# A change to a kernel

A Trainium2 kernel in raw Bass. Each change is traced through the code before it is run; then its result is given, and at the end why.

## The inputs

From the reference program:

~~~python
kernel_name = 'mk_gnn_ffn_d1_gnn_r8_4c4149'
~~~

The reference program's inputs, by name, type and shape:

~~~text
x: float32 [6250, 256]
src: int32 [100000]
dst: int32 [100000]
edge_weight1: float32 [100000, 1]
L0_gnn_mW1: float32 [513, 256]
L0_gnn_mb1: float32 [256]
L0_gnn_ln_g: float32 [256]
L0_gnn_ln_b: float32 [256]
L0_gnn_mW2: float32 [256, 256]
L0_gnn_mb2: float32 [256]
L0_gnn_uW1: float32 [512, 256]
L0_gnn_ub1: float32 [256]
L0_gnn_uW2: float32 [256, 256]
L0_gnn_ub2: float32 [256]
L0_ffn_router_w: float32 [8, 256]
L0_ffn_w1: float32 [8, 256, 256]
L0_ffn_b1: float32 [8, 256]
L0_ffn_w2: float32 [8, 256, 256]
L0_ffn_b2: float32 [8, 256]
~~~

## The kernel

This version passes the check below. Parts that the changes do not touch are left out, as marked.

~~~python
from contextlib import ExitStack
import concourse.bass as bass
from concourse import mybir
F32 = mybir.dt.float32
F32R = mybir.dt.float32r
BF16 = mybir.dt.bfloat16
I32 = mybir.dt.int32
U32 = mybir.dt.uint32
ALU = mybir.AluOpType
ACT = mybir.ActivationFunctionType
AX_X = mybir.AxisListType.X
ds = bass.ds
P = 128
D = 256
KC = D // P
# ... lines 16 to 19 left out
BIN = P - 2
BINS = -(-NODES // BIN)
# ... lines 22 to 25 left out
PIECE = 4
LINE = 1024
PIECES = (EC + PIECE * BINS) // PIECE
PACK = 2 * PIECE
LOOSE = P // 2 * (PIECE - 1)
PACKS = LOOSE // PACK
TILES = (EP * EC + (PIECE + 2 * (PACK - 1) + P - 1) * BINS) // P
GROUPS = -(-TILES // 2)
TILES = 2 * GROUPS
RING = 8
AHEAD = RING // 4
TABLE_P = P
TABLE_C = -(-TILES // TABLE_P)
SLOTS = TILES * P
WORDS = 4
FIRSTS = BINS * P * PIECE
# ... lines 42 to 45 left out
ROWS = BINS * BIN
XROW = D + 4
MOE_SHIFT = 8
MOE_TILE = 1 << MOE_SHIFT
MOE_TILES = (2 * NODES - EXPERTS) // MOE_TILE + EXPERTS
REGION = NODES + MOE_TILE
BATCH = 5
# ... lines 53 to 57 left out
def hold(engine, semaphore, value):
    engine.wait_ge(semaphore, value)
    engine.nop(nofuse=True)
# ... lines 61 to 64 left out
def gnn_ffn(nc, t, out):
    with ExitStack() as whole:
        whole.enter_context(nc.allow_non_contiguous_dma("small transposed parameters"))
        node_rows = whole.enter_context(nc.sbuf_tensor("node_rows", [P, BINS, XROW], F32))
        dram = {
            "b_rows": nc.dram_tensor("b_rows", (BINS * BIN, D), F32).ap(),
            "u_rows": nc.dram_tensor("u_rows", (BINS * BIN, D), F32).ap(),
            "xh_rows": nc.dram_tensor("xh_rows", (BINS * BIN, D), F32).ap(),
            "sorted_edges": nc.dram_tensor("sorted_edges", (SLOTS + FIRSTS + P * LINE, WORDS), F32).ap(),
            "edge_words": nc.dram_tensor("edge_words", (WORDS - 1, TILES, P), F32).ap(),
            "tile_bins": nc.dram_tensor("tile_bins", (TABLE_P * TABLE_C,), I32).ap(),
        }
        ident = whole.enter_context(nc.sbuf_tensor("ident", [P, P], F32))
        with ExitStack() as edges:
            kept = {
# ... lines 80 to 87 stand in the diff
            messages(nc, dram, node_rows, ident, kept, used)
        dram["by_expert"] = nc.dram_tensor("by_expert", (EXPERTS * (REGION + MOE_TILE), XROW), F32).ap()
        dram["y_rows"] = nc.dram_tensor("y_rows", (2 * ROWS + 2 * EXPERTS * MOE_TILE, D), F32).ap()
        with ExitStack() as rest:
            def sb(name, shape, dt=F32):
                return rest.enter_context(nc.sbuf_tensor(name, shape, dt))
# ... lines 94 to 97 left out
            with ExitStack() as weights:
                w = {"hi": [], "lo": [], "raw": [], "in": weights.enter_context(nc.semaphore("expert_weights_in"))}
# ... lines 100 to 109 left out
def nodes_and_sort(nc, t, dram, node_rows, ident, kept):
    a_hi, a_lo, slots = kept["a_hi"], kept["a_lo"], kept["slots"]
    with ExitStack() as ctx:
        def sb(name, shape, dt=F32):
            return ctx.enter_context(nc.sbuf_tensor(name, shape, dt))
        used = []
        def sem(name):
            used.append(ctx.enter_context(nc.semaphore(name)))
            return used[-1]
        def psum(name):
            return ctx.enter_context(nc.psum_tensor(name, [P, 512], F32))
# ... lines 121 to 126 left out
        before = sb("before", [P, P])
        ones = sb("ones", [P, P])
        w1a = sb("w1a", [P, KC, D])
        w1b = sb("w1b", [P, KC, D])
        u1a = sb("u1a", [P, KC, D])
# ... lines 132 to 143 left out
        ht = sb("ht", [P, 2, KC, BIN])
        u_out = sb("u_out", [P, 2, D])
        xh_out = sb("xh_out", [P, 2, D])
        with ExitStack() as early:
            w2 = early.enter_context(nc.sbuf_tensor("w2", [P, KC, D], F32))
        b_out = sb("b_out", [P, 2, D])
        at = [kept["a_at"]]
        def early_sb(name, shape, dt=F32):
            size = 2 if dt is BF16 else 4
            for n in shape[1:]:
                size *= n
# ... lines 155 to 160 stand in the diff
        wc_hi = early_sb("wc_hi", [1, D], F32R)
        wc_lo = early_sb("wc_lo", [1, D], F32R)
        at[0] = kept["a_at"] + 8192
# ... lines 164 to 212 left out
        at[0] = pay_at
# ... lines 214 to 229 left out
        at[0] = pay_at
# ... lines 231 to 233 left out
        banks = ctx.enter_context(nc.psum_tensor("banks", [P, 6 * 512], F32))
        ps_t = [banks[:, k * 512:k * 512 + KC * BIN] for k in range(2)]
        ps_a = [banks[:, (2 + k) * 512:(2 + k) * 512 + D] for k in range(2)]
        ps_b = [banks[:, (4 + k) * 512:(4 + k) * 512 + D] for k in range(2)]
        ps_u = [banks[:, (4 + k) * 512 + D:(5 + k) * 512] for k in range(2)]
# ... lines 239 to 241 left out
        ps_s = [ps_n, ps_c]
# ... lines 243 to 271 left out
        pay_part = sem("pay_part")
        pay_ready = sem("pay_ready")
        placing = sem("placing")
        place_ready = sem("place_ready")
        scattered = sem("scattered")
        filled = sem("filled")
        cleared = sem("cleared")
        loose_in = sem("loose_in")
        pack_consts = sem("pack_consts")
        loose_copied = sem("loose_copied")
        packing = sem("packing")
# ... lines 283 to 290 stand in the diff
        table_out = sem("table_out")
# ... lines 292 to 295 left out
        w2_split = sem("w2_split")
# ... lines 297 to 299 left out
        rstd_ready = sem("rstd_ready")
# ... lines 301 to 306 stand in the diff
        xh_part = sem("xh_part")
        outs_ready = sem("outs_ready")
        outs_stored = [sem("outs_stored0"), sem("outs_stored1")]
        block = ctx.enter_context(nc.Block())
# ... lines 311 to 324 left out
        def pairs_of(x, p, k):
# ... lines 326 to 331 stand in the diff
        by_piece = dram["sorted_edges"].rearrange("(r e) w -> r (e w)", e=PIECE)
        by_pack = dram["sorted_edges"].rearrange("(r e) w -> r (e w)", e=PACK)
        @block.sync
        def _(sp):
# ... lines 336 to 343 left out
                         t["x"][0:(BINS - 1) * BIN, :].rearrange("(b p) f -> p b f", p=BIN)).then_inc(x_in, 16)
# ... lines 345 to 352 stand in the diff
            sp.wait_ge(wc_ready, 1)
            for table, row in ((a_hi, wc_hi), (a_lo, wc_lo)):
# ... lines 355 to 358 left out
            for i in range(BINS):
                k = i % 2
                sp.wait_ge(outs_ready, 3 * i + 3)
                for buf, name in ((b_out, "b_rows"), (u_out, "u_rows"), (xh_out, "xh_rows")):
                    sp.dma_start(dram[name][i * BIN:(i + 1) * BIN, :], buf[0:BIN, k, :]).then_inc(outs_stored[k], 16)
# ... lines 364 to 370 left out
                sp.dma_start(by_tile[0:n, b, :], dram["sorted_edges"][b * P * P:(b * P + n) * P, :]
                             .rearrange("(t p) w -> t (p w)", p=P)).then_inc(by_tile_in[b], 16)
# ... lines 373 to 384 left out
        def _(pool):
# ... lines 386 to 393 left out
            nc.gpsimd.iota(blank_no[:], [[0, BINS], [-1, PIECE]], base=PIECE, channel_multiplier=0,
                           allow_small_or_imprecise_dtypes=True).then_inc(pool_consts, 1)
            nc.gpsimd.iota(blank_hi[:], [[P, BINS], [0, PIECE]], base=2 * LINE * 8, channel_multiplier=0,
                           allow_small_or_imprecise_dtypes=True).then_inc(pool_consts, 1)
            nc.gpsimd.iota(piece_no[:], [[1, PIECES]], base=0, channel_multiplier=0,
                           allow_small_or_imprecise_dtypes=True).then_inc(pool_consts, 1)
            nc.gpsimd.iota(row_at[:], [[1, 1]], base=SLOTS // PIECE, channel_multiplier=1,
                           allow_small_or_imprecise_dtypes=True).then_inc(pool_consts, 1)
            nc.gpsimd.iota(blank_at[:], [[1, PIECES]], base=(SLOTS + FIRSTS) // PIECE, channel_multiplier=LINE // PIECE,
                           allow_small_or_imprecise_dtypes=True).then_inc(pool_consts, 1)
# ... lines 404 to 407 left out
            nc.gpsimd.affine_select(out=before[:], in_=before[:], compare_op=ALU.is_ge, fill=0.0, base=-1,
                                    pattern=[[1, P]], channel_multiplier=-1).then_inc(masks_cut, 1)
            nc.gpsimd.affine_select(out=ident[:], in_=ident[:], compare_op=ALU.not_equal, fill=1.0, base=0,
                                    pattern=[[-1, P]], channel_multiplier=1).then_inc(masks_cut, 1)
# ... lines 412 to 418 stand in the diff
                scatter(n)
# ... lines 420 to 424 left out
            nc.gpsimd.iota(pos[:], [[1, LOOSE]], base=1, channel_multiplier=0,
                           allow_small_or_imprecise_dtypes=True).then_inc(pack_consts, 1)
            nc.gpsimd.memset(none[:], -1.0).then_inc(pack_consts, 1)
            nc.gpsimd.iota(pack_far[:], [[1, PACKS]], base=(SLOTS + FIRSTS) // PACK, channel_multiplier=PACKS,
                           allow_small_or_imprecise_dtypes=True).then_inc(pack_consts, 1)
            pool.wait_ge(pack_ready, 1)
            for n in range(PACKS):
                nc.gpsimd.indirect_dma_start(
                    by_pack, bass.IndirectOffsetOnAxis(ap=pack_place[:, n:n + 1], axis=0),
                    packed[:, n * PACK:(n + 1) * PACK, :].rearrange("h e w -> h (e w)"), None).then_inc(scattered, 16)
# ... lines 435 to 445 left out
        def _(act):
# ... lines 447 to 484 left out
            nc.scalar.activation(by_word[:, :, :, 1], row_int[:], ACT.Copy, bias=-1.0).then_inc(pay_ready, 1)
            act.wait_ge(fields, 2)
            nc.scalar.activation(by_word[:, :, :, 0], dst_int[:], ACT.Copy).then_inc(pay_ready, 1)
            act.wait_ge(pay_part, 1)
            nc.scalar.nop().then_inc(pay_ready, 1)
            def turned(i):
# ... lines 491 to 494 left out
                nc.scalar.activation(ht[:, k], ps_t[k].rearrange("p (c n) -> p c n", c=KC), ACT.Copy
                                     ).then_inc(ht_ready, 1)
            turned(0)
            for i in range(BINS):
# ... lines 499 to 505 stand in the diff
                                 ).then_inc(loose_copied, 1)
            act.wait_ge(xh_part, BINS)
            nc.scalar.activation(node_rows[:].rearrange("p b f -> p (b f)"), zero[:].broadcast_to([P, BINS * XROW]),
                                 ACT.Copy)
            for b in range(1, BLOCKS, 2):
# ... lines 511 to 517 stand in the diff
            pe.wait_ge(masks_cut, 3)
            pe.wait_ge(split_ready, 4)
            for c, (mask, of) in enumerate(((before, whole), (ones, whole), (low_half, rest), (ones, rest))):
                mm = pe.matmul(ps_n[:, c * BINS:(c + 1) * BINS], mask[:], of[:], start=True, stop=True)
            mm.then_inc(summed, 1)
# ... lines 523 to 529 left out
            mm.then_inc(c_mul, 1)
            pe.wait_ge(w2_split, 4)
# ... lines 532 to 534 left out
            def turn(i):
                k = i % 2
                pe.wait_ge(h_ready, i + 1)
                if i >= 2:
                    pe.wait_ge(ht_ready, i - 1)
# ... lines 540 to 544 left out
            for i in range(BINS):
# ... lines 546 to 548 left out
                pe.wait_ge(ht_ready, i + 1)
# ... lines 550 to 558 stand in the diff
                n = min(P, TILES - b * P)
                pe.wait_ge(by_tile_in[b], 16)
# ... lines 561 to 567 stand in the diff
        def _(dve):
# ... lines 569 to 581 stand in the diff
            nc.vector.tensor_copy(blank_key[:], blank_hi[:]).then_inc(edges_set, 1)
# ... lines 583 to 588 left out
            nc.vector.tensor_scalar(bin_of[:], src_f[:], 1.0 / BIN, 0.5 / BIN - 0.5, ALU.mult,
# ... lines 590 to 609 left out
                nc.vector.tensor_scalar(waste_d[n % 2][:], bin_of[:], kept["iota"][:, b:b + 1], 0.0,
                                        ALU.is_equal, ALU.add, accum_out=counts[:, b:b + 1]).then_inc(counted, 1)
# ... lines 612 to 757 left out
            nc.vector.tensor_copy(wc_hi[:], wc[:]).then_inc(w2_split, 1)
            dve.wait_ge(c_mul, 1)
            for c in range(KC):
                nc.vector.tensor_scalar(w2[:, c, :], w2[:, c, :], gcol[:, c:c + 1], None, ALU.mult
                                        ).then_inc(w2_split, 1)
            nc.vector.scalar_tensor_tensor(out=minus_c[:], in0=b2_row[:], scalar=-1.0, in1=ps_c[0:1, 0:D],
                                           op0=ALU.mult, op1=ALU.subtract).then_inc(w2_split, 1)
            dve.wait_ge(w2_split, 4)
            nc.vector.tensor_tensor(wc_lo[:], wc[:], wc_hi[:].bitcast(F32), ALU.subtract).then_inc(wc_ready, 1)
            dve.wait_ge(c_mul, 2)
            for c in range(KC):
                centred = nc.vector.scalar_tensor_tensor(out=w2[:, c, :], in0=ps_n[:, 0:D], scalar=-1.0 / D,
# ... lines 770 to 776 stand in the diff
                    dve.wait_ge(xh_part, i - 2)
                nc.vector.tensor_scalar(h[0:BIN, i % 3, :], node_rows[0:BIN, i, 0:D], mv[0:BIN, i, 0:1],
# ... lines 779 to 786 stand in the diff
                    normed(i + 2)
                dve.wait_ge(h_ready, i + 1)
                if i >= 2:
# ... lines 790 to 795 stand in the diff
                nc.vector.tensor_tensor(u_out[0:BIN, k, :], ps_u[k][0:BIN, :], ub1_all[0:BIN, :], ALU.add
                                        ).then_inc(outs_ready, 1)
                dve.wait_ge(xh_part, i + 1)
# ... lines 799 to 806 stand in the diff
            dve.wait_ge(packing, 1)
# ... lines 808 to 811 left out
            nc.vector.tensor_tensor(gap[:], pos[:], real_so_far[:], ALU.subtract).then_inc(packing, 1)
            dve.wait_ge(packing, 3)
            nc.vector.tensor_tensor(move[0][:], gap[:], real[:], ALU.mult).then_inc(packing, 1)
# ... lines 815 to 840 left out
            nc.vector.tensor_scalar(pack_to[:], kept["iota"][0:H, 0:PACKS], pack_base[:, 0:1], None, ALU.add
                                    ).then_inc(packing, 1)
# ... lines 843 to 848 left out
            for b in range(0, BLOCKS, 2):
# ... lines 850 to 861 stand in the diff
        def sem(name):
            return ctx.enter_context(nc.semaphore(name))
# ... lines 864 to 872 stand in the diff
        rstd = sb("rstd_m", [P, RING, 2])
# ... lines 874 to 880 stand in the diff
        ps_rt = psum("ps_rt")
        ps_z = psum("ps_z")
        ps_agg = psum("ps_agg")
# ... lines 884 to 886 left out
        b_landed = [sem(f"b_landed{r}") for r in range(RING)]
# ... lines 888 to 894 stand in the diff
        tile_stats = sem("tile_stats")
        stats_ready = sem("stats_ready")
        eps_added = sem("eps_added")
        rstd_ready = sem("rstd_ready")
# ... lines 899 to 905 stand in the diff
        added = sem("added")
        block = ctx.enter_context(nc.Block())
# ... lines 908 to 918 left out
        def _(sp):
            sp.dma_start(tile_bin[:], one_row(dram["tile_bins"])).then_inc(table_in, 16)
            sp.wait_ge(table_in, 16)
            def step(j, r, live):
                n = RING * j + r
                if r % AHEAD or not live(0):
                    return
# ... lines 926 to 947 stand in the diff
                    if live(RING):
                        hold(pool, part_ready, n - RING + 1)
                    hold(pool, dst_ready, n + 1)
                    for i in range(2):
                        nc.gpsimd.indirect_dma_start(
                            rows[r][:, i, :], None, dram["b_rows"],
                            bass.IndirectOffsetOnAxis(ap=dst_row[:, r, i:i + 1], axis=0)).then_inc(b_landed[r], 16)
                if live(2):
                    g, q = n - 2, (r - 2) % RING
                    hold(pool, stats_ready, g + 1)
                    nc.gpsimd.tensor_scalar(mv[:, q, :, 1], mv[:, q, :, 1], 1.0, LN_EPS, ALU.mult,
# ... lines 959 to 963 left out
        def _(act):
            def place_rows(n, r):
# ... lines 966 to 971 stand in the diff
                    place_rows(n + 1, (r + 1) % RING)
                if live(4):
                    g, q = n - 4, (r - 4) % RING
                    act.wait_ge(shift_ready, g + 1)
                    for i in range(2):
                        nm = nc.scalar.activation(rows[q][:, i, :], rows[q][:, i, :], ACT.Identity,
                                                  bias=shift[:, q, i:i + 1], scale=rstd[:, q, i:i + 1])
                    nm.then_inc(norm_ready, 1)
                if live(6):
                    g, k = n - 6, (r - 6) % 2
# ... lines 982 to 994 stand in the diff
                    nc.scalar.activation(x[:], x[:], ACT.Silu).then_inc(silu_ready, 1)
            pipeline(act, step, 6)
        @block.tensor
        def _(pe):
            pe.wait_ge(table_in, 16)
            def step(j, r, live):
                n = RING * j + r
                if live(1):
                    b = [pe.value_load(tile_bin[0:1, ds(2 * (n - 1) + i, 1)], min_val=0, max_val=BINS - 1)
# ... lines 1004 to 1025 stand in the diff
                                              rows[q][:, i, c * P:(c + 1) * P], ident[:])
                    tr.then_inc(rows_turned, 1)
                if live(6):
                    g, k, q = n - 6, (r - 6) % 2, (r - 6) % RING
                    pe.wait_ge(msg_ready, g + 1)
                    pe.wait_ge(onehot_ready, g + 1)
# ... lines 1032 to 1056 stand in the diff
                def add_sums(i, d):
                    g, k = n - d, (r - d) % 2
                    dve.wait_ge(part_ready, g + 1)
                    dve.wait_ge(added, 2 * g + i + 1)
                    sums = node_rows[0:BIN, ds(b[i], 1), 0:D]
                    nc.vector.tensor_tensor(sums, sums, ps_agg[k][0:BIN, i * D:(i + 1) * D]
                                            .rearrange("p (o f) -> p o f", o=1), ALU.add).then_inc(added, 1)
                if live(4):
                    g, q = n - 4, (r - 4) % RING
                    dve.wait_ge(rstd_ready, g + 1)
                    for i in range(2):
                        sh = nc.vector.scalar_tensor_tensor(
                            out=shift[:, q, i:i + 1], in0=mv[:, q, i, 0:1], scalar=rstd[:, q, i:i + 1], in1=one[:],
                            op0=ALU.mult, op1=ALU.subtract, reverse1=True)
                    sh.then_inc(shift_ready, 1)
                if live(0):
                    if live(RING):
# ... lines 1074 to 1088 stand in the diff
                    add_sums(0, 7)
                if live(2):
                    g, q = n - 2, (r - 2) % RING
                    dve.wait_ge(silu_ready, g + 1)
                    for i in range(2):
# ... lines 1094 to 1102 stand in the diff
                if live(1):
                    g, q = n - 1, (r - 1) % RING
                    dve.wait_ge(a_gathered, g + 1)
                    dve.wait_ge(b_landed[q], 32 * (j + (r >= 1)))
                    x = rows[q][:].rearrange("p i f -> p (i f)")
                    nc.vector.tensor_tensor(x, x, ps_pre[q % 2][:], ALU.add).then_inc(pre_ready, 1)
            pipeline(dve, step, 7, turns=1)
def update(nc, t, dram, node_rows, ident, w, shares, spread, tile_e, tile_off):
    R, TURNED = 4, 2
    E = EXPERTS
    with ExitStack() as ctx:
        def sb(name, shape, dt=F32):
            return ctx.enter_context(nc.sbuf_tensor(f"{name}_up", shape, dt))
        def sem(name):
            return ctx.enter_context(nc.semaphore(name))
        def psum(name):
            return ctx.enter_context(nc.psum_tensor(name, [P, 512], F32))
# ... lines 1120 to 1130 left out
        ids = sb("ids", [P, 2, BINS])
# ... lines 1132 to 1136 left out
        pcol = sb("pcol", [P, 1])
        before = sb("before_u", [P, P])
# ... lines 1139 to 1150 left out
        both = [sb(f"both{i}", [P, BATCH, E]) for i in range(2)]
# ... lines 1152 to 1220 left out
        def due(g):
            return 0 <= g < BINS
# ... lines 1223 to 1226 left out
        def _(sp):
# ... lines 1228 to 1255 left out
            for e in range(E):
                at = sp.value_load(tail[0:1, e:e + 1], min_val=0, max_val=(E - 1) * REGION + NODES)
                sp.dma_start(dram["by_expert"][ds(at, MOE_TILE), :].rearrange("(p i) n -> p i n", i=2), blank[:, e]
# ... lines 1259 to 1262 left out
        @block.gpsimd
# ... lines 1264 to 1270 stand in the diff
            nc.gpsimd.iota(pcol[:], [[0, 1]], base=0, channel_multiplier=1, allow_small_or_imprecise_dtypes=True
                           ).then_inc(consts, 1)
            nc.gpsimd.iota(index[:], [[0, BATCH], [1, E]], base=0, channel_multiplier=0,
                           allow_small_or_imprecise_dtypes=True).then_inc(consts, 1)
            nc.gpsimd.iota(region[:], [[0, BATCH], [REGION, E]], base=0, channel_multiplier=0,
                           allow_small_or_imprecise_dtypes=True).then_inc(consts, 1)
            nc.gpsimd.iota(tri[:], [[1, E], [-1, E]], base=0, channel_multiplier=0,
                           allow_small_or_imprecise_dtypes=True).then_inc(consts, 1)
            nc.gpsimd.iota(tile_k[:], [[1, MOE_TILES], [0, E]], base=0, channel_multiplier=0,
                           allow_small_or_imprecise_dtypes=True).then_inc(consts, 1)
            nc.gpsimd.iota(tile_256k[:], [[MOE_TILE, MOE_TILES]], base=0, channel_multiplier=0,
                           allow_small_or_imprecise_dtypes=True).then_inc(consts, 1)
# ... lines 1283 to 1596 left out
def experts(nc, dram, node_rows, ident, w, shares, spread, tile_e, tile_off, out):
# ... lines 1598 to 1601 left out
    with ExitStack() as ctx:
        def sb(name, shape, dt=F32):
            return ctx.enter_context(nc.sbuf_tensor(name, shape, dt))
        def sem(name):
            return ctx.enter_context(nc.semaphore(name))
# ... lines 1607 to 1616 left out
        def psum(name):
            return [ctx.enter_context(nc.psum_tensor(f"{name}{k}", [P, 512], F32)) for k in range(2)]
# ... lines 1619 to 1640 left out
        def due(k):
            return 0 <= k < T
        def expert(engine, k):
            return engine.value_load(tile_e[0:1, k:k + 1], min_val=0, max_val=E - 1)
        @block.sync
        def _(sp):
            for k in range(T):
# ... lines 1648 to 1650 left out
                at = sp.value_load(tile_off[0:1, k:k + 1], min_val=0, max_val=E * REGION + (E - 1) * MOE_TILE)
                sp.dma_start(x[:, k % X], dram["by_expert"][ds(at, MOE_TILE), :].rearrange("(p i) n -> p i n", i=2)
                             ).then_inc(x_in[k % X], 16)
            for r in range(X):
                sp.wait_ge(y_sent[r], 32 * len(range(r, T, X)))
# ... lines 1656 to 1662 stand in the diff
            for k in range(T):
                hold(pool, y_kept, k + 1)
                for i in range(2):
                    nc.gpsimd.indirect_dma_start(
                        dram["y_rows"], bass.IndirectOffsetOnAxis(ap=x[:, k % X, i, D:D + 1].bitcast(I32), axis=0),
                        y[:, k % Y, i, :], None).then_inc(y_sent[k % X], 16)
        @block.scalar
        def _(act):
            for n in range(T + 4):
# ... lines 1672 to 1699 left out
                if n < BINS:
                    nc.scalar.activation(node_rows[0:BIN, n, 0:D], node_rows[0:BIN, n, 0:D], ACT.Identity,
                                         bias=spread["mv"][0:BIN, n, 0:1], scale=spread["gain"][0:BIN, n:n + 1]
                                         ).then_inc(base_ready, 1)
            for n in range(BINS):
                act.wait_ge(second_added, n + 1)
                act.dma_start(out[n * BIN:n * BIN + rows(n), :], node_rows[0:rows(n), n, 0:D]).then_inc(stored, 16)
# ... lines 1707 to 1712 stand in the diff
                    if n >= 2:
# ... lines 1714 to 1717 left out
                                              x[:, n % X, i, c * P:(c + 1) * P], ident[:])
# ... lines 1719 to 1725 stand in the diff
                    for i in range(2):
                        to = ps_y[k % 2][:, i * D:(i + 1) * D]
                        rows = slice(i * P, (i + 1) * P)
                        for q in range(KC):
                            for a, b in ((g_hi, w_hi), (g_hi, w_lo), (g_lo, w_hi)):
                                mm = pe.matmul(to, a[:, k % R, q, rows],
                                               b[1][:, ds(e, 1), q, :].rearrange("p o n -> p (o n)"),
                                               start=(q == 0 and b is w_hi and a is g_hi),
                                               stop=(q == KC - 1 and a is g_lo))
                    mm.then_inc(y_ready, 1)
                k = n - 1
                if due(k):
# ... lines 1738 to 1742 left out
                    for m in range(KC):
                        to = ps_h[k % 2][:, m * MOE_TILE:(m + 1) * MOE_TILE]
                        i = 0
                        for a, b in ((w1_hi, x_hi), (w1_lo, x_hi), (w1_hi, x_lo)):
                            for q in range(KC):
# ... lines 1748 to 1753 stand in the diff
            for n in range(T + 6):
                k = n - 5
                if due(k):
# ... lines 1757 to 1814 left out
~~~

## The check

Each version is built for the chip and then run in the instruction-level simulator with its race detector on. The run must end, and the outputs must be finite and agree with the reference within bounds. A version can fail by a data race, a semaphore race, a deadlock, NaN or inf, wrong values, a read of memory that it has not written, or a refusal by the build. The simulator fills memory that was never written with NaN and refuses most reads of bytes that still belong to an earlier tile.

## Change 1, to the kernel above

~~~diff
--- before.py
+++ after.py
@@ -80,8 +80,10 @@
                 "a_at": nc.sbuf_base,
                 "a_hi": edges.enter_context(nc.sbuf_tensor("a_hi", [P, BINS, D], F32R)),
                 "a_lo": edges.enter_context(nc.sbuf_tensor("a_lo", [P, BINS, D], F32R)),
-                "slots": edges.enter_context(nc.sbuf_tensor("slots", [P, TILES, WORDS], F32)),
-                "w2": edges.enter_context(nc.sbuf_tensor("w2_c", [P, KC, D], F32)),
+                "slots_at": nc.sbuf_base,
+                "slots": edges.enter_context(nc.sbuf_tensor("slots", [P, TILES, 2], F32)),
+                "w2_hi": edges.enter_context(nc.sbuf_tensor("w2_hi", [P, KC, D], F32R)),
+                "w2_lo": edges.enter_context(nc.sbuf_tensor("w2_lo", [P, KC, D], F32R)),
                 "iota": edges.enter_context(nc.sbuf_tensor("iota", [P, P], F32)),
             }
             used = nodes_and_sort(nc, t, dram, node_rows, ident, kept)
@@ -155,6 +157,9 @@
             where = at[0]
             at[0] += -(-size // 32) * 32
             return nc.alloc_sbuf_tensor_at(name, shape, dt, offset=where)
+        at[0] = kept["slots_at"]
+        hd = early_sb("hd", [P, 2, KC, BIN])
+        at[0] = kept["a_at"]
         b2_row = early_sb("b2_row", [1, D])
         minus_c = early_sb("minus_c", [1, D])
         wc = early_sb("wc", [1, D])
@@ -283,8 +288,6 @@
         pack_ready = sem("pack_ready")
         by_tile_in = [sem(f"by_tile_in{b}") for b in range(BLOCKS)]
         by_tile_turned = sem("by_tile_turned")
-        words_ready = sem("words_ready")
-        words_out = [sem(f"words_out{i}") for i in range(3)]
         slots_even = sem("slots_even")
         slots_odd = sem("slots_odd")
         table_ready = sem("table_ready")
@@ -301,6 +304,9 @@
         h_ready = sem("h_ready")
         h_turned = sem("h_turned")
         ht_ready = sem("ht_ready")
+        hd_ready = sem("hd_ready")
+        words_ready = sem("words_ready")
+        words_out = [sem(f"words_out{i}") for i in range(3)]
         node_mul = sem("node_mul")
         a_hi_ready = sem("a_hi_ready")
         a_lo_ready = sem("a_lo_ready")
@@ -326,6 +332,8 @@
             m = max(p // k - 1, 1)
             g = LINE // (2 * p)
             return x[:, 0:g * m * k].rearrange("p (g m i) -> p g m i", g=g, m=m)
+        by_piece = dram["sorted_edges"].rearrange("(r e) w -> r (e w)", e=PIECE)
+        by_pack = dram["sorted_edges"].rearrange("(r e) w -> r (e w)", e=PACK)
         def words_apart(b):
             rows = (u_out, xh_out, b_out)[b % 3][:].rearrange("p i f -> p (i f)")[:, 0:(WORDS - 1) * P]
             return rows.rearrange("p (w e) -> p w e", w=WORDS - 1)
@@ -345,8 +353,10 @@
             sp.wait_ge(last_clear, 1)
             sp.dma_start(node_rows[0:LAST, BINS - 1, 0:D], t["x"][(BINS - 1) * BIN:, :]).then_inc(x_in, 16)
             sp.wait_ge(cleared, 1)
-            sp.dma_start(dram["sorted_edges"][0:SLOTS, :].rearrange("(p t) w -> p t w", p=P), slots[:]
-                         ).then_inc(filled, 16)
+            empty = slots[:].rearrange("p (t h) w -> p t (h w)", h=2)
+            for part in range(2):
+                sp.dma_start(dram["sorted_edges"][0:SLOTS, :].rearrange("(p h t) w -> p h t w", p=P, h=2)[:, part],
+                             empty).then_inc(filled, 16)
             sp.wait_ge(table_ready, 1)
             sp.dma_start(dram["tile_bins"].rearrange("(p j) -> p j", p=TABLE_P), bins_i[0:TABLE_P, :]
                          ).then_inc(table_out, 16)
@@ -412,7 +422,7 @@
             def scatter(n):
                 nc.gpsimd.indirect_dma_start(by_piece, bass.IndirectOffsetOnAxis(ap=place[:, n:n + 1], axis=0),
                                              pay[:, n, :], None).then_inc(scattered, 16)
-            pool.wait_ge(filled, 16)
+            pool.wait_ge(filled, 32)
             pool.wait_ge(place_ready, 1)
             pool.wait_ge(pay_ready, 4)
             for n in range(EARLY_PIECES):
@@ -499,7 +509,8 @@
                 if i + 1 < BINS:
                     turned(i + 1)
                 act.wait_ge(node_mul, i + 1)
-                nc.scalar.activation(a_hi[0:BIN, i, :], ps_a[i % 2][0:BIN, :], ACT.Copy).then_inc(a_hi_ready, 1)
+                nc.scalar.activation(a_hi[0:BIN, i, :], ps_a[i % 2][0:BIN, :], ACT.Copy, scale=0.5
+                                     ).then_inc(a_hi_ready, 1)
             act.wait_ge(loose_in, 16)
             nc.scalar.activation(packed[:].rearrange("h (p e) w -> h p (e w)", e=PIECE - 1),
                                  loose[:, :, 1:PIECE, :].rearrange("h p e w -> h p (e w)"), ACT.Copy
@@ -511,7 +522,7 @@
                 n = min(P, TILES - b * P)
                 act.wait_ge(by_tile_turned, b + 1)
                 nc.scalar.activation(slots[:, b * P:b * P + n, :],
-                                     ps_s[1][:].rearrange("p (w t) -> p t w", w=WORDS)[:, 0:n, :], ACT.Copy
+                                     ps_s[1][:, 0:2 * P].rearrange("p (w t) -> p t w", w=2)[:, 0:n, :], ACT.Copy
                                      ).then_inc(slots_odd, 1)
         @block.tensor
         def _(pe):
@@ -550,9 +561,11 @@
                 if i >= 2:
                     pe.wait_ge(outs_ready, 3 * (i - 1))
                     pe.wait_ge(a_lo_ready, i - 1)
-                for ps, w in ((ps_a, w1a), (ps_b, w1b), (ps_u, u1a)):
+                for ps, of, w in ((ps_b, ht, w1b), (ps_u, ht, u1a), (ps_a, hd, w1a)):
+                    if of is hd:
+                        pe.wait_ge(hd_ready, 2 * (i + 1))
                     for c in range(KC):
-                        mm = pe.matmul(ps[k][0:BIN, :], ht[:, k, c, :], w[:, c, :], start=(c == 0),
+                        mm = pe.matmul(ps[k][0:BIN, :], of[:, k, c, :], w[:, c, :], start=(c == 0),
                                        stop=(c == KC - 1))
                 mm.then_inc(node_mul, 1)
             for b in range(BLOCKS):
@@ -561,7 +574,7 @@
                 if b >= 2:
                     pe.wait_ge(slots_odd if b % 2 else slots_even, b // 2)
                 words = by_tile[0:n, b, :].rearrange("t (p w) -> t p w", w=WORDS)
-                for w in range(WORDS):
+                for w in range(2):
                     tr = pe.transpose(ps_s[b % 2][:, w * P:w * P + n], words[:, :, w], ident[0:n, 0:n])
                 tr.then_inc(by_tile_turned, 1)
         @block.vector
@@ -569,13 +582,14 @@
             for dst, value in ((srci, NODES), (dsti, 0), (wgt, 0.0)):
                 nc.vector.memset(dst[96:EP, REAL:], value).then_inc(pads_set, 1)
             nc.vector.memset(node_rows[:, BINS - 1, :], 0.0).then_inc(last_clear, 1)
+            empty = slots[:].rearrange("p (t h) w -> p t (h w)", h=2)
             nc.vector.memset(slots[:], 0.0).then_inc(edges_set, 1)
             nc.vector.memset(no_key[:], BLANK).then_inc(edges_set, 1)
             nc.vector.memset(key[:, EC + BINS * PIECE:], BLANK).then_inc(edges_set, 1)
             nc.vector.memset(weight[:, EC + BINS * PIECE:], 0.0).then_inc(weights_set, 1)
             nc.vector.memset(signs[:, 0:1], float(EC)).then_inc(edges_set, 1)
             dve.wait_ge(edges_set, 4)
-            nc.vector.memset(slots[:, :, 1:2], -1.0).then_inc(cleared, 1)
+            nc.vector.memset(empty[:, :, 1:2], -1.0).then_inc(cleared, 1)
             dve.wait_ge(pool_consts, 13)
             nc.vector.tensor_scalar(edge_of[:], kept["iota"][:, 0:BINS // 2], -1.0, -0.5, ALU.mult, ALU.add
                                     ).then_inc(edges_set, 1)
@@ -770,7 +784,9 @@
                                                          in1=w2[:, c, :], op0=ALU.mult, op1=ALU.add)
             centred.then_inc(w2_centred, 1)
             dve.wait_ge(w2_centred, 1)
-            nc.vector.tensor_copy(kept["w2"][:], w2[:]).then_inc(w2_split, 1)
+            nc.vector.tensor_copy(kept["w2_hi"][:], w2[:]).then_inc(w2_split, 1)
+            dve.wait_ge(w2_split, 5)
+            nc.vector.tensor_tensor(kept["w2_lo"][:], w2[:], kept["w2_hi"][:].bitcast(F32), ALU.subtract)
             def normed(i):
                 if i >= 3:
                     dve.wait_ge(h_turned, i - 2)
@@ -779,8 +795,18 @@
                                         rstd[0:BIN, i:i + 1], ALU.subtract, ALU.mult).then_inc(h_ready, 1)
             dve.wait_ge(rstd_ready, 1)
             dve.wait_ge(wc_out, 16 * 4)
+            def steps_of(i):
+                k = i % 2
+                dve.wait_ge(ht_ready, i + 1)
+                if i == 0:
+                    dve.wait_ge(filled, 32)
+                nc.vector.tensor_tensor(hd[:, k, :, 1:BIN], ht[:, k, :, 1:BIN], ht[:, k, :, 0:BIN - 1], ALU.subtract
+                                        ).then_inc(hd_ready, 1)
+                nc.vector.tensor_tensor(hd[:, k, :, 0:1], ht[:, k, :, 0:1], ht[:, k, :, BIN - 1:BIN], ALU.add
+                                        ).then_inc(hd_ready, 1)
             normed(0)
             normed(1)
+            steps_of(0)
             for i in range(BINS):
                 k = i % 2
                 if i + 2 < BINS:
@@ -790,6 +816,8 @@
                     dve.wait_ge(outs_stored[k], 16 * 3 * (i // 2))
                 nc.vector.tensor_tensor(xh_out[0:BIN, k, :], h[0:BIN, i % 3, :], node_rows[0:BIN, i, 0:D], ALU.add
                                         ).then_inc(xh_part, 1)
+                if i + 1 < BINS:
+                    steps_of(i + 1)
                 dve.wait_ge(node_mul, i + 1)
                 nc.vector.tensor_tensor(b_out[0:BIN, k, :], ps_b[k][0:BIN, :], b1_all[0:BIN, :], ALU.add
                                         ).then_inc(outs_ready, 1)
@@ -799,8 +827,9 @@
                 nc.vector.tensor_tensor(xh_out[0:BIN, k, :], xh_out[0:BIN, k, :], ub2_all[0:BIN, :], ALU.add
                                         ).then_inc(outs_ready, 1)
                 dve.wait_ge(a_hi_ready, i + 1)
-                nc.vector.tensor_tensor(a_lo[0:BIN, i, :], ps_a[k][0:BIN, :], a_hi[0:BIN, i, :].bitcast(F32),
-                                        ALU.subtract).then_inc(a_lo_ready, 1)
+                nc.vector.scalar_tensor_tensor(out=a_lo[0:BIN, i, :], in0=ps_a[k][0:BIN, :], scalar=0.5,
+                                               in1=a_hi[0:BIN, i, :].bitcast(F32), op0=ALU.mult, op1=ALU.subtract
+                                               ).then_inc(a_lo_ready, 1)
             dve.wait_ge(loose_in, 16)
             nc.vector.tensor_scalar(real[:].rearrange("h (p e) -> h p e", e=PIECE - 1), loose[:, :, 1:PIECE, 1], 0.0,
                                     None, ALU.is_ge).then_inc(packing, 1)
@@ -850,12 +879,12 @@
                 n = min(P, TILES - b * P)
                 dve.wait_ge(by_tile_turned, b + 1)
                 nc.vector.tensor_copy(slots[:, b * P:b * P + n, :],
-                                      ps_s[0][:].rearrange("p (w t) -> p t w", w=WORDS)[:, 0:n, :]
+                                      ps_s[0][:, 0:2 * P].rearrange("p (w t) -> p t w", w=2)[:, 0:n, :]
                                       ).then_inc(slots_even, 1)
         return used
 def messages(nc, dram, node_rows, ident, kept, used):
     a_hi, a_lo, slots, iota = kept["a_hi"], kept["a_lo"], kept["slots"], kept["iota"]
-    w2 = kept["w2"]
+    w2_hi, w2_lo = kept["w2_hi"], kept["w2_lo"]
     with ExitStack() as ctx:
         def sb(name, shape, dt=F32):
             return ctx.enter_context(nc.sbuf_tensor(name, shape, dt))
@@ -864,9 +893,9 @@
         tile_bin = sb("tile_bin", [1, TABLE_P * TABLE_C], I32)
         dst_row = sb("dst_row", [P, RING, 2], I32)
         onehot = sb("onehot", [P, RING, 2, BIN])
-        onehot_t = sb("onehot_t", [P, 2 * AHEAD, 2, P], F32R)
+        signs_t = sb("signs_t", [P, 2 * AHEAD, 2, P], F32R)
         rows_of = sb("rows_of", [P, 2 * AHEAD, 2, P])
-        pcol = sb("pcol_m", [P, 1])
+        edge_at = sb("edge_at", [P, 1])
         rows = [sb(f"rows{r}", [P, 2, D]) for r in range(RING)]
         st6 = sb("st6_m", [P, 2, 6])
         mv = sb("mv_m", [P, RING, 2, 2])
@@ -874,7 +903,8 @@
         shift = sb("shift", [P, RING, 2])
         half = sb("half_m", [P, 2])
         one = sb("one_m", [P, 1])
-        t_rows = sb("t_rows", [P, 2, 2, KC, P])
+        t_hi = sb("t_hi", [P, 2, 2, KC, P], F32R)
+        t_lo = sb("t_lo", [P, 2, 2, KC, P], F32R)
         def psum(name, n=2, width=512):
             return [ctx.enter_context(nc.psum_tensor(f"{name}{k}", [P, width], F32)) for k in range(n)]
         ps_pre = psum("ps_pre")
@@ -888,7 +918,7 @@
         onehot_ready = sem("onehot_ready")
         rows_in = [sem(f"rows_in{h}") for h in range(2)]
         weights_in = [sem(f"weights_in{h}") for h in range(2)]
-        onehot_t_ready = sem("onehot_t_ready")
+        signs_ready = sem("signs_ready")
         a_gathered = sem("a_gathered")
         pre_ready = sem("pre_ready")
         silu_ready = sem("silu_ready")
@@ -899,7 +929,8 @@
         shift_ready = sem("shift_ready")
         norm_ready = sem("norm_ready")
         rows_turned = sem("rows_turned")
-        t_ready = sem("t_ready")
+        hi_ready = sem("hi_ready")
+        lo_ready = sem("lo_ready")
         z_ready = sem("z_ready")
         msg_ready = sem("msg_ready")
         part_ready = sem("part_ready")
@@ -926,22 +957,23 @@
                 q = r % (2 * AHEAD)
                 h, many = q // AHEAD, AHEAD if not isinstance(n, int) else min(AHEAD, GROUPS - n)
                 if live(2 * AHEAD):
-                    hold(sp, onehot_t_ready, n - 2 * AHEAD + many)
+                    hold(sp, signs_ready, n - 2 * AHEAD + many)
                 sp.dma_start(rows_of[:, q:q + many].rearrange("p g i e -> p (g i) e"),
                              dram["edge_words"][0:1, ds(2 * n, 2 * many), :].broadcast_to([P, 2 * many, P])
                              ).then_inc(rows_in[h], 16)
                 if live(2 * AHEAD):
                     hold(sp, a_gathered, n - 2 * AHEAD + many)
-                sp.dma_start(onehot_t[BIN:P, q:q + many].rearrange("p g i e -> p (g i) e").bitcast(F32),
+                sp.dma_start(signs_t[BIN:P, q:q + many].rearrange("p g i e -> p (g i) e").bitcast(F32),
                              dram["edge_words"][1:WORDS - 1, ds(2 * n, 2 * many), :]).then_inc(weights_in[h], 16)
             pipeline(sp, step, 0)
         @block.gpsimd
         def _(pool):
             pool.sem_clear(range(used[0].num, used[-1].num + 1))
             nc.gpsimd.memset(half[:], -0.5).then_inc(start, 1)
-            nc.gpsimd.iota(pcol[:], [[0, 1]], base=0, channel_multiplier=1, allow_small_or_imprecise_dtypes=True
+            nc.gpsimd.iota(edge_at[:], [[0, 1]], base=0, channel_multiplier=-1, allow_small_or_imprecise_dtypes=True
                            ).then_inc(start, 1)
             pool.wait_ge(start, 2)
+            nc.gpsimd.tensor_scalar(edge_at[:], edge_at[:], 1.0, 0.5, ALU.mult, ALU.add).then_inc(start, 1)
             def step(j, r, live):
                 n = RING * j + r
                 if live(0):
@@ -966,6 +998,7 @@
                 nc.scalar.activation(dst_row[:, r, :], slots[:, ds(2 * n, 2), 0], ACT.Copy
                                      ).then_inc(dst_ready, 1)
             place_rows(0, 0)
+            act.wait_ge(start, 3)
             def step(j, r, live):
                 n = RING * j + r
                 if live(-1):
@@ -982,13 +1015,20 @@
                     act.wait_ge(z_ready, g + 1)
                     nc.scalar.activation(rows[(r - 6) % RING][:], ps_z[k][:].rearrange("p (i n) -> p i n", i=2), ACT.Silu
                                          ).then_inc(msg_ready, 1)
+                if live(0):
+                    q = r % (2 * AHEAD)
+                    act.wait_ge(rows_in[q // AHEAD], 16 * (2 * j + r // 4 + 1))
+                    if live(2 * AHEAD):
+                        act.wait_ge(a_gathered, n - 2 * AHEAD + 1)
+                    nc.scalar.activation(signs_t[0:BIN, q], rows_of[0:BIN, q], ACT.Sign, bias=edge_at[0:BIN, 0:1]
+                                         ).then_inc(signs_ready, 1)
                 if live(4):
                     g, k = n - 4, (r - 4) % 2
                     act.wait_ge(rows_turned, g + 1)
                     if live(4 + 2):
                         act.wait_ge(z_ready, g - 1)
-                    nc.scalar.activation(t_rows[:, k].rearrange("p i c e -> p (i c e)"), ps_rt[k][:], ACT.Copy
-                                         ).then_inc(t_ready, 1)
+                    nc.scalar.activation(t_hi[:, k].rearrange("p i c e -> p (i c e)"), ps_rt[k][:], ACT.Copy
+                                         ).then_inc(hi_ready, 1)
                 if live(1):
                     g, x = n - 1, rows[(r - 1) % RING]
                     act.wait_ge(pre_ready, g + 1)
@@ -1004,22 +1044,22 @@
                          for i in range(2)]
                 if live(1):
                     g, k, q = n - 1, (r - 1) % 2, (r - 1) % (2 * AHEAD)
-                    pe.wait_ge(onehot_t_ready, g + 1)
+                    pe.wait_ge(signs_ready, g + 1)
                     pe.wait_ge(weights_in[q // AHEAD], 16 * (2 * j + (r + 3) // 4))
                     if live(1 + 2):
                         pe.wait_ge(pre_ready, g - 1)
                     for i in range(2):
                         pre = ps_pre[k][:, i * D:(i + 1) * D]
-                        pe.matmul(pre, onehot_t[:, q, i, :], a_hi[:, ds(b[i], 1), :].rearrange("p o f -> p (o f)"),
+                        pe.matmul(pre, signs_t[:, q, i, :], a_hi[:, ds(b[i], 1), :].rearrange("p o f -> p (o f)"),
                                   start=True, stop=False)
-                        mm = pe.matmul(pre, onehot_t[:, q, i, :],
+                        mm = pe.matmul(pre, signs_t[:, q, i, :],
                                        a_lo[:, ds(b[i], 1), :].rearrange("p o f -> p (o f)"), start=False, stop=True)
                     mm.then_inc(a_gathered, 1)
                 if live(4):
                     g, k, q = n - 4, (r - 4) % 2, (r - 4) % RING
                     pe.wait_ge(norm_ready, g + 1)
                     if live(4 + 2):
-                        pe.wait_ge(t_ready, g - 1)
+                        pe.wait_ge(lo_ready, g - 1)
                     for i in range(2):
                         for c in range(KC):
                             tr = pe.transpose(ps_rt[k][:, (i * KC + c) * P:(i * KC + c + 1) * P],
@@ -1032,25 +1072,26 @@
                     if live(6 + 2):
                         pe.wait_ge(added, 2 * g - 1)
                     for i in range(2):
-                        mm = pe.matmul(ps_agg[k][0:BIN, i * D:(i + 1) * D], onehot[:, q, i, 0:BIN], rows[q][:, i, :],
+                        mm = pe.matmul(ps_agg[k][0:BIN, i * D:(i + 1) * D], onehot[:, q, i, :], rows[q][:, i, :],
                                        start=True, stop=True)
                     mm.then_inc(part_ready, 1)
                 if live(5):
                     g, k = n - 5, (r - 5) % 2
-                    pe.wait_ge(t_ready, g + 1)
+                    pe.wait_ge(lo_ready, g + 1)
                     if live(5 + 2):
                         pe.wait_ge(msg_ready, g - 1)
                     for i in range(2):
                         z = ps_z[k][:, i * D:(i + 1) * D]
                         for c in range(KC):
-                            mm = pe.matmul(z, t_rows[:, k, i, c, :], w2[:, c, :], start=(c == 0), stop=(c == KC - 1))
+                            pe.matmul(z, t_hi[:, k, i, c, :], w2_hi[:, c, :], start=(c == 0), stop=False)
+                            pe.matmul(z, t_hi[:, k, i, c, :], w2_lo[:, c, :], start=False, stop=False)
+                            mm = pe.matmul(z, t_lo[:, k, i, c, :], w2_hi[:, c, :], start=False, stop=(c == KC - 1))
                     mm.then_inc(z_ready, 1)
             pipeline(pe, step, 6)
         @block.vector
         def _(dve):
             nc.vector.memset(one[:], 1.0).then_inc(added, 1)
             dve.wait_ge(table_in, 16)
-            dve.wait_ge(start, 2)
             def step(j, r, live):
                 n = RING * j + r
                 b = {}
@@ -1074,15 +1115,9 @@
                         dve.wait_ge(part_ready, n - RING + 1)
                     tiles = slots[:, ds(2 * n, 2), :]
                     nc.vector.tensor_tensor(
-                        onehot[:, r, :, 0:BIN],
+                        onehot[:, r],
                         iota[:, 0:BIN].rearrange("p (o n) -> p o n", o=1).broadcast_to([P, 2, BIN]),
                         tiles[:, :, 1:2].broadcast_to([P, 2, BIN]), ALU.is_equal).then_inc(onehot_ready, 1)
-                    q = r % (2 * AHEAD)
-                    dve.wait_ge(rows_in[q // AHEAD], 16 * (2 * j + r // 4 + 1))
-                    if live(2 * AHEAD):
-                        dve.wait_ge(a_gathered, n - 2 * AHEAD + 1)
-                    nc.vector.tensor_scalar(onehot_t[0:BIN, q], rows_of[0:BIN, q], pcol[0:BIN, :], None, ALU.is_equal
-                                            ).then_inc(onehot_t_ready, 1)
                 if live(7):
                     for i in range(2):
                         b[i] = dve.value_load(tile_bin[0:1, ds(2 * (n - 7) + i, 1)], min_val=0, max_val=BINS - 1)
@@ -1094,9 +1129,18 @@
                         nc.vector.bn_stats(st6[:, i, :], rows[q][:, i, :]).then_inc(tile_stats, 1)
                 if live(7):
                     add_sums(1, 7)
+                if live(5):
+                    g, k = n - 5, (r - 5) % 2
+                    dve.wait_ge(hi_ready, g + 1)
+                    if live(2):
+                        dve.wait_ge(tile_stats, 2 * (n - 2) + 2)
+                    nc.vector.tensor_tensor(t_lo[:, k].rearrange("p i c e -> p (i c e)"), ps_rt[k][:],
+                                            t_hi[:, k].rearrange("p i c e -> p (i c e)").bitcast(F32),
+                                            ALU.subtract).then_inc(lo_ready, 1)
                 if live(2):
                     g, q = n - 2, (r - 2) % RING
-                    hold(dve, tile_stats, 2 * g + 2)
+                    if not live(5):
+                        dve.wait_ge(tile_stats, 2 * g + 2)
                     for i in range(2):
                         ag = nc.vector.bn_aggr(mv[:, q, i, :], st6[:, i, :])
                     ag.then_inc(stats_ready, 1)
@@ -1264,7 +1308,7 @@
         def _(pool):
             nc.gpsimd.memset(half[:], -0.5).then_inc(consts, 1)
             for k in range(2):
-                nc.gpsimd.iota(ids[:, k, :], [[BIN, BINS]], base=k * ROWS, channel_multiplier=1,
+                nc.gpsimd.iota(ids[:, k, :], [[2 * BIN, BINS]], base=k, channel_multiplier=2,
                                allow_small_or_imprecise_dtypes=True).then_inc(consts, 1)
             nc.gpsimd.iota(before[:], [[1, P]], base=0, channel_multiplier=-1, allow_small_or_imprecise_dtypes=True
                            ).then_inc(consts, 1)
@@ -1656,7 +1700,7 @@
             for n in range(BINS):
                 if n >= F:
                     sp.wait_ge(second_added, n - F + 1)
-                both = dram["y_rows"][0:2 * ROWS, :].rearrange("(k b p) n -> b p k n", k=2, p=BIN)
+                both = dram["y_rows"][0:2 * ROWS, :].rearrange("(b p k) n -> b p k n", k=2, p=BIN)
                 sp.dma_start(y_back[0:rows(n), n % F, :, :], both[n, 0:rows(n)]).then_inc(y_in[n % F], 16)
         @block.gpsimd
         def _(pool):
@@ -1707,6 +1751,7 @@
             act.wait_ge(stored, 16 * BINS)
         @block.tensor
         def _(pe):
+            e_of = {}
             for n in range(T + 5):
                 if due(n):
                     pe.wait_ge(x_in[n % X], 16 * (n // X + 1))
@@ -1719,7 +1764,7 @@
                     tr.then_inc(x_turned, 1)
                 k = n - 4
                 if due(k):
-                    e = expert(pe, k)
+                    e = e_of[k] if k in e_of else expert(pe, k)
                     pe.wait_ge(g_lo_ready, k + 1)
                     if k >= 2:
                         pe.wait_ge(y_kept, k - 1)
@@ -1748,6 +1793,8 @@
                                 mm = pe.matmul(to, a[:, k % 2, q, m * P:(m + 1) * P], b[:, k % 2, q, :],
                                                start=(i == 0), stop=(i == 3 * KC - 1))
                                 i += 1
+                        if m == 0 and due(k - 2):
+                            e_of[k - 2] = expert(pe, k - 2)
                     mm.then_inc(h_ready, 1)
         @block.vector
         def _(dve):
~~~

### Trace

1. Hunks in order.
   - `slots` shrinks to 2 words. `w2_hi`/`w2_lo` in F32R replace `w2`, and `slots_at` is recorded.
   - `hd` is placed over `slots`. `words_*` semaphores move and `hd_ready` is new. `by_piece`/`by_pack` are defined twice.
   - The DRAM fill becomes two DMAs and `filled` is awaited at 32.
   - `a_hi`/`a_lo` carry 0.5. PE runs ps_b, ps_u, then ps_a from `hd`. Two words are turned per block instead of four.
   - `steps_of` is added on the vector queue.
   - In `messages`, `signs_t` from ACT.Sign replaces `onehot_t`. `t_hi`/`t_lo` replace `t_rows`, and `z` takes three products per c. The `start` wait leaves dve, and a `tile_stats` hold becomes a plain wait.
   - `ids` and `both` change layout. `e_of` preloads expert numbers.

2. Fill. `empty` is [P, TILES/2, 4], and TILES = 2·GROUPS is even. The DRAM view `(p h t) w` with h=2 gives [P, TILES/2, 4] for each part. Column 1 of each 4-word row is -1, as before. Both DMAs add 16 to `filled`, and pool awaits 32, the full sum.

3. Does `hd` overlap anything alive? It takes 2·2·126·4 = 2016 bytes, and `slots` has 8·TILES, so 252 tiles suffice. Keys are padded from EC+4·BINS to LINE=1024, while `blank_at` ties PIECES to that line. The exact EC is in left-out lines, so the margin is inferred rather than added up.
   - First use of the bytes is the fill source. `steps_of(0)` has `dve.wait_ge(filled, 32)` before writing.
   - Last use is the PE matmul of i=BINS-1. `slots` is rewritten after `by_tile_turned`, incremented by a later PE transpose, and the Trainium skill's TensorE page states that matmuls complete in program order. Closed.

4. `hd` ring.
   - Trip 0: dve awaits `ht_ready` 1, writes columns 1..125 and column 0, and `hd_ready` reaches 2. PE awaits 2(0+1)=2.
   - Trip i: `steps_of(i+1)` adds 2. It overwrites slot (i+1)%2, read by matmul i-1, and trip i-1 had already passed `node_mul` i. Closed.
   - Does ACT overwrite `ht` under dve's read? `turned(i+2)` follows ACT's wait for `node_mul` i+1. That increment comes after the matmul that awaited `hd_ready` 2(i+1). Ordered.
   - Cycle? `steps_of(i+1)` needs `turned(i+1)`, which ACT issues before its wait on `node_mul` i+1. Matmul i needs only `steps_of(i)` and older outputs. With `turn(i+1)` on either side of matmul i, the chain moves backwards in i. No cycle.

5. ps_b and ps_u share a bank. The ps_b group ends before ps_u opens with start, so the cleared bits spoil no open sum. ps_a has its own bank, and its c=1 matmul carries `node_mul` last.

6. Algebra. With s_p = sign(r-p+0.5), the sum over p≤r of hd_p is h_r + h_125. The sum over p>r is h_125 - h_r. The difference is 2h_r, and scale 0.5 restores a_r. `a_lo` is 0.5·ps - a_hi, consistent. Rows 126 and 127 of `a_hi` hold wc by DMA and take no 0.5, and their `signs_t` rows are DMA weights, so they stay right. A blank slot with r=-1 now gathers -h_125 instead of 0: finite, and its `onehot` row is zero, so it adds nothing. Error grows over 126 terms but stays near fp32 size with hi plus lo.

7. `w2_lo`. `w2_split` increments are 1 (wc_hi), 2 (columns), 1 (minus_c), then 1 (w2_hi) = 5, and dve awaits 5 before reading `w2_hi`. `b_out` reuses the bytes of the early `w2`. It is written later on the same vector queue, after `dve.wait_ge(h_ready, i + 1)`, and `normed(0)`, which raises `h_ready` first, stands behind the last read of `w2`. The missing increment on `w2_lo` matters only to readers in the next Block, beyond this block's end; the old copy was likewise awaited by nobody by count. Its first reader is `z` for group 0, many steps in.

8. `edge_at`: iota gives -p. Pool awaits `start` 2, computes -p+0.5 and brings `start` to 3, and ACT awaits 3 before `step`. The removed dve wait guarded `pcol`, which no longer exists; `one` is dve's own.

9. `signs_t`. At group n ACT awaits `rows_in` at the old value, and `a_gathered` n-3 before reusing slot n%4. SP reuses `rows_of` after `signs_ready` and the weights rows after `a_gathered`. ACT touches 0:126 and the DMA 126:128, disjoint. PE waits for both.

10. `t_hi`/`t_lo`, group g.
   - ACT awaits `rows_turned` g+1 and `z_ready` g-1, then writes `t_hi`. dve awaits `hi_ready` g+1, so `t_lo`'s old reader is also finished. The ACT and dve reads of ps_rt are serial. PE rewrites ps_rt after `lo_ready` g-1, that is group g-2. No bank conflict.
   - `t_lo` takes one PSUM input and one SBUF input, which is legal, and all `z` operands are F32R.
   - Cycle over step s: PE's `z` at s needs dve's live(5) at s, which needs `hi_ready` from ACT at s-1, which needs PE's transposes at s-1. dve at s ends on `a_gathered` of s-1 from the front of PE step s, and PE's live(1) there needs ACT's signs of s-1. ACT's signs at s wait for `rows_in` and for `a_gathered` of group s-4, and SP's load behind `rows_in` waits only for `signs_ready` and `a_gathered` of older groups. Everything goes back in steps.

11. `tile_stats`: in trips with live(5) and live(2) the wait 2(n-2)+2 stands before the subtract, ahead of `bn_aggr` on the same queue. In trips 2 to 4 the else branch waits. In the tail live(2) is false.

12. `ids` = 2(126b+p)+k, and `both` reads `(b p k)`: the same address. `e_of`: at n, the value for k-2 = n-3 is loaded and used at n+1 as (n+1)-4. The last two fall back to `expert`. The number of loads is unchanged.

13. Space: `messages` gains 2 KiB (`w2_lo`) and 4 KiB (`t_lo`) and loses 8·TILES, at least about 2 KiB by step 3. The total lies in left-out lines. Semaphores grow by one in `nodes_and_sort` and by one in `messages`. `sem_clear` still spans `used`, with the moved names inside it.

14. Every pursued suspicion closed. The riskiest new access is `hd` laid over `slots`; `dve.wait_ge(filled, 32)` closes its start and `by_tile_turned` its end. The forecast is a pass, with residual doubt about left-out users of `filled`, the space total and the size of `slots`.

Verdict before the run: it passes the check (chance of passing: 80 in 100).

### Result

The version passed the check.

## Why change 1 passed

A near version failed with a semaphore race:

~~~text
SemaphoreRace: Pool (I-401) waits for semaphore $139 filled >= 16, which can be met by SP (I-138) (incremented it to 16) and also by SP (I-139) (incremented it to 32): on hardware the wait may pass after either.
~~~

From that version to this one:

~~~diff
--- before.py
+++ after.py
@@ -279,7 +279,4 @@
         placing = sem("placing")
         place_ready = sem("place_ready")
-        hd_ready = sem("hd_ready")
-        words_ready = sem("words_ready")
-        words_out = [sem(f"words_out{i}") for i in range(3)]
         scattered = sem("scattered")
         filled = sem("filled")
@@ -308,4 +305,7 @@
         h_turned = sem("h_turned")
         ht_ready = sem("ht_ready")
+        hd_ready = sem("hd_ready")
+        words_ready = sem("words_ready")
+        words_out = [sem(f"words_out{i}") for i in range(3)]
         node_mul = sem("node_mul")
         a_hi_ready = sem("a_hi_ready")
@@ -423,5 +423,5 @@
                 nc.gpsimd.indirect_dma_start(by_piece, bass.IndirectOffsetOnAxis(ap=place[:, n:n + 1], axis=0),
                                              pay[:, n, :], None).then_inc(scattered, 16)
-            pool.wait_ge(filled, 16)
+            pool.wait_ge(filled, 32)
             pool.wait_ge(place_ready, 1)
             pool.wait_ge(pay_ready, 4)
@@ -799,4 +799,6 @@
                 k = i % 2
                 dve.wait_ge(ht_ready, i + 1)
+                if i == 0:
+                    dve.wait_ge(filled, 32)
                 nc.vector.tensor_tensor(hd[:, k, :, 1:BIN], ht[:, k, :, 1:BIN], ht[:, k, :, 0:BIN - 1], ALU.subtract
                                         ).then_inc(hd_ready, 1)
~~~

Two places carry the risk. The fill of `sorted_edges` is now two DMAs from `slots`, each adding 16 to `filled`, and `hd` is laid over the bytes they read.

Pool's wait is `pool.wait_ge(filled, 32)`, the sum of both. In the near version it was `pool.wait_ge(filled, 16)`, and the message names it: Pool (I-401) waits for 16, which SP (I-138) can meet and SP (I-139) can also meet. The rule comes from the message: a wait that an uncounted increment can also meet is a semaphore race when that increment is ordered neither after the wait nor after the increments that the wait counted. The DMA skill page gives the hardware ground: engines finish independently, and two DMAs in flight on one semaphore can fill a count before either has wholly landed. `scatter` could then write rows that a fill still overwrites. At 32 every increment of both DMAs is needed.

`dve.wait_ge(filled, 32)` in `steps_of(0)` likewise holds the first write of `hd` until both fills have read `slots`. The near version lacked it, but its message is about Pool's wait only; that overlap alone was not run.

At the other end, `slots` is rewritten after `by_tile_turned`, raised by a PE transpose later than the last matmul on `hd`. The move of `hd_ready`, `words_ready` and `words_out` in the list plays no part in the message.

The trace in hindsight. The forecast was right. Steps 2 and 3 decided it: both DMAs sum to 32, and the same count guards `hd`.

Step 3 is false in "First use of the bytes is the fill source": the two `memset` writes on `slots` come first, ordered by `cleared`.

Step 11 is false in "In the tail live(2) is false": groups GROUPS-2 and GROUPS-1 reach that branch at n = GROUPS and GROUPS+1. There live(5) holds too, so the wait before the subtract still covers `bn_aggr`.

Step 3's margin for 2016 bytes and step 13's space total rested on left-out lines; the pass settles that it builds and that outputs agree in the simulator.

To carry over. When one DMA is split into several that increment the same semaphore, and the later increments are ordered neither after the earlier ones nor after the wait, raise every wait on it to the full sum, and give any buffer laid over the DMAs' source the same wait, or a wait on something ordered after it, before its first write.
